# Decoder layer: self-attention, context attention, and gated MLP with packed quantized weights

A Trainium2 kernel in raw Bass, and a series of changes to it. Each change is traced through the code, then its result is given.

The kernel runs one decoder layer over four batches: self-attention, attention against a context input, and a gated MLP whose weights arrive packed with separate scales. Every engine has its own instruction stream, and counted semaphores alone order them. During setup, TensorE transposes the gate, up and down scales, ScalarE copies them into `gu_st[0]`, `gu_st[1]` and `d_st`, GpSimd multiplies each by a factor, and the sync queue stores them in the DRAM tensor `scale_t`. These staging buffers borrow memory that later phases need: `gu_st[0]` lies in the part of `X` that holds batches 2 and 3, `gu_st[1]` in `prob_t`, and `d_st` in `v_beyond`. Store semaphores therefore hold back the later writes until the stores have finished reading.

## The inputs

The reference program's inputs, by name, type and shape:

~~~text
x: float32 [4, 512, 512]
ctx_1024: float32 [4, 512, 256]
L0_attn_Wq: float32 [512, 512]
L0_attn_Wk: float32 [512, 512]
L0_attn_Wv: float32 [512, 512]
L0_attn_Wo: float32 [512, 512]
L0_xattn_Wq: float32 [128, 256]
L0_xattn_bq: float32 [128]
L0_xattn_Wk: float32 [128, 256]
L0_xattn_bk: float32 [128]
L0_ffn_gate_W_packed: int32 [4096, 256]
L0_ffn_gate_scales: float32 [4096, 16]
L0_ffn_up_W_packed: int32 [4096, 256]
L0_ffn_up_scales: float32 [4096, 16]
L0_ffn_down_W_packed: int32 [512, 2048]
L0_ffn_down_scales: float32 [512, 128]
~~~

## The kernel

This version passes the check below. Parts that the changes do not touch are left out, as marked.

~~~python
from contextlib import ExitStack
import numpy as np
import concourse.bass as bass
from concourse import mybir
F32 = mybir.dt.float32
F16 = mybir.dt.float16
I32 = mybir.dt.int32
U32 = mybir.dt.uint32
I16 = mybir.dt.int16
U8 = mybir.dt.uint8
ALU = mybir.AluOpType
ACT = mybir.ActivationFunctionType
AX = mybir.AxisListType
RMAX = bass.bass_isa.ReduceOp.max
P = 128
B, T, D = 4, 512, 512
HEADS, DH = 16, 32
C, DX = 256, 128
F = 4096
QBLOCK = 32
TT = T // P
KT = D // P
HG = HEADS // 4
UNITS = HG * TT
NB = F // 256
HALF = 768
EPS = 1e-5
XS = 2.0 ** 11
QS = 2.0 ** -18
AS = 2.0 ** 14
TOP = 127 + 12
CAP = 127 + 60
LUT = 2.0 ** 14
NEG = -3.0e38
WEIGHTS = ("q", "k", "v", "o")
SG, SU, SD = 4, 5, 6
class Steps:
    def __init__(self, eng, sem, base, per):
        self.eng, self.sem, self.base, self.per, self.k = eng, sem, base, per, 0
    def mark(self, ins):
        ins.then_inc(self.sem, 1)
        self.k += 1
    def settle(self):
        self.eng.wait_ge(self.sem, self.base + self.k)
    def end(self):
        assert self.k == self.per, (self.k, self.per)
def decoder_layer(nc, x, ctx_1024, Wq, Wk, Wv, Wo, xWq, xbq, xWk, xbk, gate_p, gate_s, up_p, up_s, down_p, down_s, out):
    with ExitStack() as ctx:
        def sem(name):
            return ctx.enter_context(nc.semaphore(name))
        def psum(name, shape, dt):
            return ctx.enter_context(nc.psum_tensor(name, shape, dt))
        def keep(name, shape, dt):
            return ctx.enter_context(nc.sbuf_tensor(name, shape, dt))
        packed_t = nc.dram_tensor("packed_t", (2 * NB, P, HALF), I16, kind="Internal").ap()
        scale_t = nc.dram_tensor("scale_t", (2 * NB, 8, HALF), F32, kind="Internal").ap()
        qk_dram = nc.dram_tensor("qk_dram", (2, 2, D, T), F16, kind="Internal").ap()
        xf_dram = nc.dram_tensor("xf_dram", (B, P, 2 * KT * T), F16, kind="Internal").ap()
        bank = [psum(f"bank{i}", [P, 512], F32) for i in range(8)]
        X = keep("X", [P, B * TT, D], F32)
# ... lines 61 to 63 left out
        C_EXP, C_NEXP, C_O, C_G, C_I, C_OUT, C_SG, C_SU, C_SD = (col[:, i:i + 1] for i in range(9))
        tmpc = keep("tmpc", [P, 4], F32)
        first = ExitStack()
        def sb(name, shape, dt):
            return first.enter_context(nc.sbuf_tensor(name, shape, dt))
# ... lines 69 to 75 left out
        V = sb("V", [P, TT, D], F32)
# ... lines 77 to 99 left out
        ds_in = o_raw[:, 1024:1536].rearrange("p (t k) -> p t k", t=KT)
        gu_st = [X[0:16, 2 * TT:4 * TT].rearrange("p t d -> p (t d)"),
                 prob_t[0:16].rearrange("p a j t -> p (a j t)")]
        d_st = v_beyond[:, 0]
        xw = v_beyond[:, 1].rearrange("p (i c) -> p i c", i=2)
        most = sb("most", [P, 7], F32)
        most_all = sb("most_all", [P, 7], F32)
        expo = sb("expo", [P, 2, 7], I32)
        pk_in = sb("pk_in", [P, 6, C], I32)
        pk_16 = sb("pk_16", [P, 6, C], F16)
        pk_t = sb("pk_t", [P, 2, HALF], I16)
        st6 = sb("st6", [P, TT, 6], F32)
        mv = sb("mv", [P, TT, 2], F32)
        var = sb("var", [P, TT], F32)
        rs = sb("rs", [P, 2, TT], F32)
        rsi = sb("rsi", [P, TT], I32)
        mx = sb("mx", [P, 2, 4], F32)
        nmx = sb("nmx", [P, 2, 4], F32)
        x_nm = sb("x_nm", [P, 4], F32)
        x_den = sb("x_den", [P, 4], F32)
        x_rden = sb("x_rden", [P, 4], F32)
        first.close()
        second = ExitStack()
        def sb2(name, shape, dt):
            return second.enter_context(nc.sbuf_tensor(name, shape, dt))
        ring = sb2("ring", [P, 8, 2, 2, HALF], F16)
        pk_in2 = sb2("pk_in2", [P, 2, HALF], I16)
        sc_in = sb2("sc_in", [P, 2, HALF], F32)
        bits = sb2("bits", [P, HALF // 2], U32)
        codes = sb2("codes", [P, 2, HALF // 2], U32)
        w_full = sb2("w_full", [P, 2, HALF], F32)
        xf = sb2("xf", [P, 2, 2, KT, T], F16)
        g_sb = sb2("g_sb", [P, 2, T], F32)
        sq = sb2("sq", [P, 2, T], F32)
        cube = sb2("cube", [P, 2, T], F32)
        th = sb2("th", [P, 2, T], F32)
        gel = sb2("gel", [P, 2, T], F32)
        inter = sb2("inter", [P, 2, T], F32)
        hid = sb2("hid", [P, 2, 2, T], F16)
        second.close()
        ld_w = [sem(f"ld_w{w}") for w in range(4)]
        ld_s, ld_x0, ld_x, ld_small = (sem(n) for n in ("ld_s", "ld_x0", "ld_x", "ld_small"))
        ld_ctx, ld_pk = sem("ld_ctx"), sem("ld_pk")
        const_ones, const_done = sem("const_ones"), sem("const_done")
        most_done, all_done, fac_step = sem("most_done"), sem("all_done"), sem("fac_step")
        w_hi, w_lo = sem("w_hi"), sem("w_lo")
        st_full, st_out, st_scaled = (sem(n) for n in ("st_full", "st_out", "st_scaled"))
        sg_stored, su_stored, sd_stored = (sem(n) for n in ("sg_stored", "su_stored", "sd_stored"))
        xw_full, xw_done = sem("xw_full"), sem("xw_done")
        ln_step = [sem(f"ln{i}_step") for i in range(3)]
        ln_done = [sem(f"ln{i}_done") for i in range(3)]
        spread_full = [sem(f"spread{i}_full") for i in range(3)]
        spread_hi = [sem(f"spread{i}_hi") for i in range(3)]
        spread_lo = [sem(f"spread{i}_lo") for i in range(3)]
        qkv_full, qk_hi, qk_lo, v_out = (sem(n) for n in ("qkv_full", "qk_hi", "qk_lo", "v_out"))
        vb_full, vb_out, e_zero_done, v_zero_done = (sem(n) for n in ("vb_full", "vb_out", "e_zero_done", "v_zero_done"))
        stacked = [sem(f"stacked{i}") for i in range(4)]
        s_full, max_done, shift_done, exp_done = (sem(n) for n in ("s_full", "max_done", "shift_done", "exp_done"))
        qk_in, t_full = [sem(f"qk_in{i}") for i in range(4)], sem("t_full")
        pt_act, pt_dve, av_done, o_done, o_hi, o_lo = (sem(n) for n in ("pt_act", "pt_dve", "av_done", "o_done", "o_hi", "o_lo"))
        den_done, rcol_done, r_full, rden_out = (sem(n) for n in ("den_done", "rcol_done", "r_full", "rden_out"))
        wo_full, x1_done, mix_full, x2_done = (sem(n) for n in ("wo_full", "x1_done", "mix_full", "x2_done"))
        ct_full, ct_done, qkx_full, qkx_done = (sem(n) for n in ("ct_full", "ct_done", "qkx_full", "qkx_done"))
        en_full, en_max, en_exp, en_step, att_full, att_hi, att_lo = (
            sem(n) for n in ("en_full", "en_max", "en_exp", "en_step", "att_full", "att_hi", "att_lo"))
        pk_conv, pk_full, pk_out0, pk_out1, pk_stored = (sem(n) for n in ("pk_conv", "pk_full", "pk_out0", "pk_out1", "pk_stored"))
        xf_stored = sem("xf_stored")
        in_pk, in_xf = [sem("in_pk0"), sem("in_pk1")], [sem("in_xf0"), sem("in_xf1")]
        dq_step, dq_full, dq_hi, dq_lo = (sem(n) for n in ("dq_step", "dq_full", "dq_hi", "dq_lo"))
        g_full, u_full, g_out, sq_out, cube_out, th_out = (sem(n) for n in ("g_full", "u_full", "g_out", "sq_out", "cube_out", "th_out"))
        gel_out, int_out, hid_hi, hid_lo, down_done, acc_full, acc_out = (
            sem(n) for n in ("gel_out", "int_out", "hid_hi", "hid_lo", "down_done", "acc_full", "acc_out"))
        out_stored, passed = sem("out_stored"), sem("passed")
        LN_PARTS = 2 * TT + 3 + 9 + TT
        ROWS = 4 * UNITS
        wide = [(i + 1) * P for i in range(TT)]
        def turn_slot(h):
            return h + 2 * (max(0, h - 2) // 16) + max(0, h // 4 - 1)
        def pack_slot(r, half):
            return (turn_slot(16 * r + 17) + 1 if r < HG - 1 else recip_slot(UNITS - 2) + 1) + half
        def recip_slot(u):
            return turn_slot(4 * u + 7) + 1 if u < UNITS - 1 else pack_slot(HG - 1, 1) + 1
        def turn_bank(slot):
            return bank[(4, 5, 7)[slot % 3]]
        def turn_read(n, slot):
            for u in range(UNITS):
                if slot == recip_slot(u):
                    return rden_out, n * UNITS + u + 1
                for j in range(4):
                    if slot == turn_slot(4 * u + j):
                        return (pt_act, n * 3 * UNITS + 3 * u + j + 1) if j < 3 else (pt_dve, n * UNITS + u + 1)
            r, half = next((r, half) for r in range(HG) for half in range(2) if slot == pack_slot(r, half))
            return (pk_out0, pk_out1)[half], n * (NB // B) + r + 1
        AHEAD = 3
        AT_RECIP, AT_DIVIDE, AT_OUT = 9, 12, 0
        AT_SUMS, AT_TURNED, AT_RECIPROCALS = 1, 3, 2
        def beyond_units(n, u):
            return n * HG * (TT - 1) + u // TT * (TT - 1) + min(u % TT + 1, TT - 1)
        def alone(eng, sem, value):
            eng.wait_ge(sem, value)
            eng.sem_inc(passed, 1)
        def walk(body):
            def run(eng):
                with eng.Fori(0, B - 1) as n:
                    body(n, False)
                body(B - 1, True)
            return run
        block = ctx.enter_context(nc.Block())
        @block.sync
        def _(sp):
            sp.sem_inc(xf_stored, 16)
            sp.dma_start(X[:, 0:TT, :], x[0].rearrange("(t p) d -> p t d", p=P)).then_inc(ld_x0, 16)
            for i, src in enumerate((gate_s, up_s)):
                sp.dma_start(gs_in[:, i].rearrange("p (n r) k -> p n (r k)", r=2),
                             src.rearrange("(n p r) k -> p n (r k)", p=P, r=2)).then_inc(ld_s, 16)
            sp.dma_start(ds_in[:], down_s.rearrange("(t p) k -> p t k", p=P)).then_inc(ld_s, 16)
            for w, src in enumerate((Wq, Wk, Wv, Wo)):
                sp.dma_start(w_raw[:, w], src.rearrange("(k p) n -> p k n", p=P)).then_inc(ld_w[w], 16)
            for i, (w, bv) in enumerate(((xWq, xbq), (xWk, xbk))):
                sp.dma_start(xw[:, i], w).then_inc(ld_small, 16)
                sp.dma_start(xb[:, i:i + 1], bv.rearrange("(p a) -> p a", a=1)).then_inc(ld_small, 16)
            def load_x(b):
                sp.dma_start(X[:, b * TT:(b + 1) * TT, :], x[b].rearrange("(t p) d -> p t d", p=P)).then_inc(ld_x, 16)
            def load_ctx(n):
                if not isinstance(n, int) or n > 0:
                    sp.wait_ge(ct_full, n * 2)
                sp.dma_start(c_in[:], ctx_1024[n].rearrange("(t p) c -> p t c", p=P) if isinstance(n, int)
                             else ctx_1024[bass.ds(n, 1)].rearrange("a (t p) c -> p (a t) c", p=P)).then_inc(ld_ctx, 16)
            def stack_heads(n, groups):
                def fetch(g):
                    c, which = g // 2, g % 2
                    sp.wait_ge(qk_in[g % 4], n * 32 + 16 * (g // 4) + 16)
                    for part in range(4):
                        hl = part % 2 if which == 0 else part // 2
                        sp.dma_start(stack[32 * part:32 * part + 32, which, 4 * c:4 * c + 4, :],
                                     qk_dram[which, hl, P * c:P * c + P, :].rearrange("(j d) t -> d j t", d=DH)).then_inc(stacked[g % 4], 16)
                for g in groups:
                    c, which = g // 2, g % 2
                    sp.wait_ge(qk_lo, n * 2 * HG + g + 1)
                    sp.dma_start(qk_dram[which, :, P * c:P * c + P, :].rearrange("a p t -> p a t"), qk[:, g % 4]).then_inc(qk_in[g % 4], 16)
                    if g > groups[0]:
                        fetch(g - 1)
                fetch(groups[-1])
            load_ctx(0)
            load_x(1)
            def store_scales(i):
                sp.wait_ge(st_scaled, 2 - i)
                for kk in range(2):
                    hb, piece = (0, kk) if i == 0 else (kk, 2 * (1 - kk))
                    dst = scale_t.rearrange("(n a) k c -> k n a c", a=2)[:, :, hb, 256 * piece:256 * piece + 256]
                    sp.dma_start(dst, gu_st[i][8 * kk:8 * kk + 8, :].rearrange("k (n c) -> k n c", n=NB)).then_inc((sg_stored, su_stored)[i], 16)
            sp.wait_ge(w_lo, 4)
            stack_heads(0, (0, 1, 2, 3))
            store_scales(1)
            stack_heads(0, (4, 5, 6, 7))
            store_scales(0)
            sp.wait_ge(sg_stored, 16 * 2)
            for b in range(2, B):
                load_x(b)
            sp.wait_ge(st_scaled, 3)
            for nb in range(NB):
                sp.dma_start(scale_t[2 * nb + 1, :, 256:768], d_st[8 * nb:8 * nb + 8, :]).then_inc(sd_stored, 16)
            def load_half(hb, slot, ready):
                sp.dma_start(pk_in2[:, slot], packed_t[bass.ds(hb, 1)].rearrange("a p c -> p (a c)")).then_inc(in_pk[ready], 16)
                rows = scale_t[bass.ds(hb, 1)]
                sp.dma_start(sc_in[:, slot], bass.AP(rows.tensor, rows.offset, [[HALF, 8], [0, 16], [1, HALF]])).then_inc(in_pk[ready], 16)
            def load_xf(b, slot, ready):
                sp.dma_start(xf[:, slot].rearrange("p a k t -> p (a k t)"),
                             xf_dram[bass.ds(b, 1)].rearrange("a p c -> p (a c)")).then_inc(in_xf[ready], 16)
            def store_xf(n):
                sp.wait_ge(spread_lo[2], (n + 1) * KT)
                sp.dma_start(xf_dram[bass.ds(n, 1)].rearrange("a p c -> p (a c)"),
                             o_t[:].rearrange("p a k t -> p (a k t)")).then_inc(xf_stored, 16)
            def load_packed(nb):
                for i, src in enumerate((gate_p, up_p)):
                    rows = src.rearrange("(n p r) w -> n p r w", p=P, r=2)
                    sp.dma_start(pk_in[:, 2 * i:2 * i + 2, :], rows[bass.ds(nb, 1)].rearrange("a p r w -> p (a r) w")).then_inc(ld_pk, 16)
                cols = down_p.rearrange("(t p) (n w) -> n p t w", p=P, w=P)
                sp.dma_start(pk_in[:, 4:6, :].rearrange("p a (b w) -> p (a b) w", w=P),
                             cols[bass.ds(nb, 1)].rearrange("a p t w -> p (a t) w")).then_inc(ld_pk, 16)
            def body(n, last):
                first_nb = n * (NB // B)
                load_packed(first_nb)
                if not last:
                    load_ctx(n + 1)
                else:
                    sp.wait_ge(sd_stored, 16 * NB)
                    sp.wait_ge(v_out, B * TT)
                    load_half(0, 0, 0)
                    load_half(1, 1, 1)
                for r in range(NB // B):
                    nb = first_nb + r
                    if r + 1 < NB // B:
                        sp.wait_ge(pk_conv, 6 * nb + 6)
                        load_packed(nb + 1)
                    sp.wait_ge(pk_out0, nb + 1)
# ... lines 296 to 298 left out
                    if last and r == 1:
                        sp.wait_ge(dq_full, 1)
                        load_half(2, 0, 0)
                sp.wait_ge(pk_stored, 32 * (first_nb + NB // B))
                if not last:
                    stack_heads(n + 1, range(2 * HG))
# ... lines 305 to 312 left out
            def mlp_loads(i2, odd, dequant, nxt):
                it = 2 * i2 + odd
                if dequant:
                    sp.wait_ge(dq_full, it + 3)
                    load_half(it + 4, odd, odd)
                if nxt:
                    if not isinstance(it, int) or it > 0:
                        sp.wait_ge(down_done, 4 * it - 1 + 1)
                    load_xf((it + 1) % B, 1 - odd, 1 - odd)
            def store(it):
                sp.wait_ge(acc_out, it + 1)
                sp.dma_start(out[it % B].rearrange("(t p) d -> p t d", p=P), X[:, (it % B) * TT:(it % B + 1) * TT, :]).then_inc(out_stored, 16)
            mlp_loads(0, 0, True, True)
            store_xf(B - 1)
            sp.wait_ge(xf_stored, 16 * B + 16)
            mlp_loads(0, 1, True, True)
            with sp.Fori(1, 14) as i2:
                mlp_loads(i2, 0, True, True)
                mlp_loads(i2, 1, True, True)
            for it in range(28, 32):
                mlp_loads(it // 2, it % 2, False, it < 31)
                if it > 28:
                    store(it - 1)
            store(31)
            sp.wait_ge(out_stored, 16 * B)
        @block.gpsimd
        def _(pool):
            nc.gpsimd.memset(ones[:], 1.0).then_inc(const_ones, 1)
            pool.wait_ge(const_ones, 1)
            nc.gpsimd.affine_select(out=mask[:], in_=ones[:], compare_op=ALU.is_ge, fill=0.0, base=3 * P,
                                    pattern=[[-1, T]], channel_multiplier=1).then_inc(const_done, 1)
            nc.gpsimd.affine_select(out=ident[:], in_=ones[:, 0:P], compare_op=ALU.is_equal, fill=0.0, base=0,
                                    pattern=[[-1, P]], channel_multiplier=1).then_inc(const_done, 1)
            nc.gpsimd.affine_select(out=ident16[:], in_=ones[:, 0:P], compare_op=ALU.is_equal, fill=0.0, base=0,
                                    pattern=[[-1, P]], channel_multiplier=1).then_inc(const_done, 1)
            pool.wait_ge(most_done, 7)
            nc.gpsimd.partition_all_reduce(most_all[:], most[:], P, RMAX).then_inc(all_done, 1)
            pool.wait_ge(fac_step, FAC_STEPS)
            pool.wait_ge(st_out, 17)
            for scales, factor in ((gu_st[1], C_SU[0:16]), (gu_st[0], C_SG[0:16]), (d_st[:], C_SD)):
                nc.gpsimd.tensor_scalar(scales, scales, factor, None, ALU.mult).then_inc(st_scaled, 1)
            def dequant_part(hb, part):
                what, nib = part // 2, part % 2
                if part == 0:
                    pool.wait_ge(dq_step, hb * 6 + 6)
                    if hb > 0:
                        pool.wait_ge(dq_lo, hb)
                full, head, tail = w_full[:, nib], ring[:, hb, 0, nib], ring[:, hb, 1, nib]
                if what == 0:
                    ins, done = nc.gpsimd.tensor_tensor(full, codes[:, nib].bitcast(F16), sc_in[:, hb % 2], ALU.mult), dq_full
                elif what == 1:
                    pool.wait_ge(dq_full, hb + 1)
                    ins, done = nc.gpsimd.tensor_copy(head, full), dq_hi
                else:
                    pool.wait_ge(dq_hi, hb + 1)
                    ins, done = nc.gpsimd.tensor_tensor(tail, full, head, ALU.subtract), dq_lo
                if nib == 1:
                    ins.then_inc(done, 1)
            def convert(nb, r, a):
                if a == 0:
                    if r > 0:
                        pool.wait_ge(pk_full, 2 * nb)
                    alone(pool, ld_pk, (nb + 1) * 48)
                nc.gpsimd.tensor_copy(pk_16[:, a], pk_in[:, a].bitcast(U8).rearrange("p (c four) -> p c four", four=4)[:, :, 0]).then_inc(pk_conv, 1)
            def masked_values(n, u):
                hg, i = u // TT, u % TT
                if u >= 2:
                    pool.wait_ge(av_done, n * UNITS + u - 1)
                if u == 0:
                    pool.wait_ge(vb_out, n * (TT - 1) + TT - 1)
                pool.wait_ge(e_zero_done, beyond_units(n, u))
                nc.gpsimd.tensor_tensor(v_zero[:, u % 2].rearrange("p (j d) -> p j d", j=4),
                                        v_beyond[:, i, P * hg:P * hg + P].rearrange("p (j d) -> p j d", j=4),
                                        e_zero[:, u % 2, :].unsqueeze(2).to_broadcast([P, 4, DH]), ALU.mult).then_inc(v_zero_done, 1)
            def out_tail(n, hg):
                pool.wait_ge(o_hi, n * HG + hg + 1)
                nc.gpsimd.tensor_tensor(o_t[:, 1, hg, :], o_sum[:], o_t[:, 0, hg, :], ALU.subtract).then_inc(o_lo, 1)
            beside = {4: (0, 0), 5: (0, 1), 8: (0, 2), 9: (0, 3), 12: (0, 4), 13: (0, 5)}
            def body(n, last):
                for u in range(UNITS):
# ... lines 393 to 397 left out
                    if i > 1:
                        for a in range(3 * i - 6, 3 * i - 3):
                            convert(n * (NB // B) + r, r, a)
                    if last and u in beside:
                        dequant_part(*beside[u])
# ... lines 403 to 408 left out
        def _(pe):
            def three(o, lhs, rhs, first, stop):
                pe.matmul(o, lhs(0), rhs(0), start=first, stop=False)
                pe.matmul(o, lhs(0), rhs(1), start=False, stop=False)
                return pe.matmul(o, lhs(1), rhs(0), start=False, stop=stop)
            def spread(st, n, banks):
                for k in range(KT):
                    for t in range(TT):
                        if st < 2:
                            src = xn[:, t, P * k:P * k + P]
                        else:
                            src = xn[:, t, 256 * (k // 2) + k % 2:256 * (k // 2) + 256:2]
                        mm = pe.transpose(bank[banks + k][:, P * t:P * t + P], src, ident[:])
                    mm.then_inc(spread_full[st], 1)
# ... lines 423 to 478 left out
            def recips(n, u):
                slot = recip_slot(u)
                pe.wait_ge(*turn_read(n, slot - 3))
                pe.wait_ge(rcol_done, n * UNITS + u + 1)
                for j in range(4):
                    mm = pe.matmul(turn_bank(slot)[32 * j:32 * j + 32, 0:P], r_col[:, u % 2, j:j + 1].to_broadcast([P, DH]), ident[:], start=True, stop=True)
                mm.then_inc(r_full, 1)
            def out_proj(n):
                pe.wait_ge(o_lo, n * HG + HG)
                pe.wait_ge(pk_out0, (n + 1) * (NB // B))
                pe.wait_ge(pk_out1, (n + 1) * (NB // B))
                for t in range(TT):
                    for k in range(KT):
                        mm = three(bank[4 + t][:], lambda a: o_t[:, a, k, P * t:P * t + P], lambda a: w_split[:, 3, a, k, :], k == 0, k == KT - 1)
                    mm.then_inc(wo_full, 1)
            def mix(n):
                pe.wait_ge(spread_lo[1], n * KT + KT)
                pe.wait_ge(att_lo, n * KT + KT)
                for t in range(TT):
                    for k in range(KT):
                        mm = three(bank[4 + t][:], lambda a: o_t[:, a, k, P * t:P * t + P], lambda a: att_t[:, a, k, :], k == 0, k == KT - 1)
                    mm.then_inc(mix_full, 1)
            def context_in(n):
                pe.wait_ge(ld_ctx, n * 16 + 16)
                for cc in range(2):
                    for t in range(TT):
                        mm = pe.transpose(bank[4 + cc][:, P * t:P * t + P], c_in[:, t, P * cc:P * cc + P], ident[:])
                    mm.then_inc(ct_full, 1)
            def context_qk(n):
                pe.wait_ge(ct_done, n * 2 + 2)
                for i in range(2):
                    for cc in range(2):
                        mm = pe.matmul(bank[6 + i][:], xw_t[:, cc, i, :], c_t[:, cc, :], start=(cc == 0), stop=(cc == 1))
                    mm.then_inc(qkx_full, 1)
            def value_sum(n, m):
                if m == 0:
                    pe.wait_ge(v_out, n * TT + TT)
                else:
                    pe.wait_ge(vb_out, n * (TT - 1) + m)
                pe.matmul(bank[3][:], mask[:, 0:P], V[:, TT - 1 - m, :], start=True, stop=True).then_inc(vb_full, 1)
            def energies(n):
                pe.wait_ge(qkx_done, n * 2 + 2)
                for m in range(TT):
                    pe.matmul(bank[4 + m][:], qk_x[:, 0, P * m:P * m + P], qk_x[:, 1, :], start=True, stop=True).then_inc(en_full, 1)
            def context_out(n, pieces):
                pe.wait_ge(en_step, n * 5 + 5)
                for k in pieces:
                    for m in range(TT):
                        mm = pe.transpose(bank[4 + k][:, P * m:P * m + P], e_p[:, m, P * k:P * k + P], ident[:])
                    mm.then_inc(att_full, 1)
            def repack(n, r):
                nb = n * (NB // B) + r
                pe.wait_ge(pk_conv, 6 * nb + 6)
                for half in range(2):
# ... lines 533 to 540 left out
            def gate_up(it, par, s):
# ... lines 542 to 547 left out
                for which in range(2):
# ... lines 549 to 552 left out
                    for k in range(KT):
                        kk, nib = k // 2, k % 2
                        if which == 0:
                            off, at = 0, 256 * kk
                        else:
                            off, at = (0, 512) if kk == 0 else (1, 0)
                        slot = g4 + 2 * nbl + off
                        def w(a):
                            if isinstance(slot, int):
                                return ring[:, slot, a, nib, at + P * r:at + P * r + P]
                            return ring[:, bass.ds(slot, 1), a, nib, at + P * r:at + P * r + P].rearrange("p a c -> p (a c)")
# ... lines 564 to 572 left out
                def w(a):
                    if isinstance(slot, int):
                        return ring[:, slot, a, r, 256:768]
                    return ring[:, bass.ds(slot, 1), a, r, 256:768].rearrange("p a c -> p (a c)")
# ... lines 577 to 588 left out
            def turn_scales():
                for g in range(17):
                    if g >= 4:
                        pe.wait_ge(st_out, g - 3)
                    for e in range(4):
                        o = bank[4 + g % 4][0:16, P * e:P * e + P] if g < 16 else bank[4][:, P * e:P * e + P]
                        mm = pe.transpose(o, gs_in[:, g // 8, 4 * (g % 8) + e, :] if g < 16 else ds_in[:, e, :], ident[:])
                    mm.then_inc(st_full, 1)
            def turn_context_weights():
                pe.wait_ge(ld_small, 64)
                pe.wait_ge(st_out, 17)
                for cc in range(2):
                    for i in range(2):
                        mm = pe.transpose(bank[5][:, 256 * cc + P * i:256 * cc + P * i + P], xw[:, i, P * cc:P * cc + P], ident[:])
                mm.then_inc(xw_full, 1)
# ... lines 604 to 693 left out
        def _(act):
            def spread_heads(st, n, banks):
                dst = xt if st == 0 else o_t
                for k in range(KT):
                    act.wait_ge(spread_full[st], n * KT + k + 1)
                    nc.scalar.activation(dst[:, 0, k, :], bank[banks + k][:], ACT.Copy, scale=XS).then_inc(spread_hi[st], 1)
            def qkv_heads(n, groups):
                for g in groups:
# ... lines 702 to 708 left out
                    else:
                        nc.scalar.copy(V[:, g - 8, :], bank[g % 4][:]).then_inc(v_out, 1)
            def exp(n, u, j):
                i = u % TT
                act.wait_ge(shift_done, n * ROWS + 4 * u + j + 1)
                if u >= 2:
                    act.wait_ge(t_full, n * ROWS + 4 * (u - 2) + j + 1)
                nc.scalar.activation(prob[:, u % 2, j, 0:wide[i]], bank[j][:, 0:wide[i]], ACT.Exp,
                                     bias=nmx[:, u % 2, j:j + 1], accum_out=den[:, u % 2, j:j + 1]).then_inc(exp_done, 1)
            def exp_zero(n, u):
                if u >= 2:
                    act.wait_ge(den_done, beyond_units(n, u - 2))
                    act.wait_ge(v_zero_done, beyond_units(n, u - 2))
                act.wait_ge(shift_done, n * ROWS + 4 * u + 4)
                nc.scalar.activation(e_zero[:, u % 2, :], nmx[:, u % 2, :], ACT.Exp).then_inc(e_zero_done, 1)
            def turned(n, u, j):
                i = u % TT
                act.wait_ge(t_full, n * ROWS + 4 * u + j + 1)
                if u >= 2:
                    act.wait_ge(av_done, n * UNITS + u - 1)
                nc.scalar.copy(prob_t[:, u % 2, j, 0:wide[i]], turn_bank(turn_slot(4 * u + j))[:, 0:wide[i]]).then_inc(pt_act, 1)
            def recip_out(n, u):
                act.wait_ge(r_full, n * UNITS + u + 1)
                if u >= 2:
                    act.wait_ge(o_done, n * UNITS + u - 1)
                nc.scalar.copy(r_den[:, u % 2, :], turn_bank(recip_slot(u))[:, 0:P]).then_inc(rden_out, 1)
            def out_head(n, hg):
                act.wait_ge(o_done, n * UNITS + 4 * hg + 4)
                if hg == 0:
                    act.wait_ge(xf_stored, n * 16 + 16)
                nc.scalar.copy(o_t[:, 0, hg, :], o_sum[:]).then_inc(o_hi, 1)
            def repacked(n, r):
                nb = n * (NB // B) + r
                act.wait_ge(pk_full, 2 * nb + 1)
                if r > 0:
                    act.wait_ge(pk_stored, 32 * nb)
                nc.scalar.copy(pk_t[:, 0], turn_bank(pack_slot(r, 0))[:].bitcast(F16)[:, 0:HALF]).then_inc(pk_out0, 1)
            def context_in(n):
                if isinstance(n, int) and n == 0:
                    act.wait_ge(su_stored, 16 * 2)
                for cc in range(2):
                    act.wait_ge(ct_full, n * 2 + cc + 1)
                    nc.scalar.copy(c_t[:, cc, :], bank[4 + cc][:]).then_inc(ct_done, 1)
            def context_qk(n):
                for i in range(2):
                    act.wait_ge(qkx_full, n * 2 + i + 1)
                    nc.scalar.activation(qk_x[:, i, :], bank[6 + i][:], ACT.Identity, bias=xb[:, i:i + 1]).then_inc(qkx_done, 1)
            def energy_exp(n):
                for m in range(TT):
                    act.wait_ge(en_max, n * TT + m + 1)
                    nc.scalar.activation(e_p[:, m, :], bank[4 + m][:], ACT.Exp, bias=x_nm[:, m:m + 1],
                                         accum_out=x_den[:, m:m + 1]).then_inc(en_exp, 1)
            def value_sum_out(n):
                if isinstance(n, int) and n == 0:
                    act.wait_ge(sd_stored, 16 * NB)
                act.wait_ge(vb_full, n * (TT - 1) + 1)
                nc.scalar.copy(v_beyond[:, TT - 2, :], bank[3][:]).then_inc(vb_out, 1)
            def context_heads(n):
                for k in range(KT):
                    act.wait_ge(att_full, n * KT + k + 1)
                    nc.scalar.copy(att_t[:, 0, k, :], bank[4 + k][:]).then_inc(att_hi, 1)
            def dequant(hb, slot):
                act.wait_ge(dq_full, hb + 1)
                nc.scalar.copy(ring[:, slot, 0] if isinstance(slot, int) else ring[:, bass.ds(slot, 1), 0].rearrange("p a b c -> p (a b) c"),
                               w_full[:]).then_inc(dq_hi, 1)
            def gate(it, s):
                q = s % 2
                step = 4 * it + s
                early = isinstance(it, int) and it == 0 and s < 2
                act.wait_ge(g_full, step + 1)
                if not early:
                    act.wait_ge(gel_out, step - 1)
                nc.scalar.activation(g_sb[:, q], bank[2 * q][:], ACT.Copy, scale=C_G).then_inc(g_out, 1)
                if not early:
                    act.wait_ge(cube_out, step - 1)
                nc.scalar.activation(sq[:, q], bank[2 * q][:], ACT.Square, scale=C_G).then_inc(sq_out, 1)
                act.wait_ge(cube_out, step + 1)
                nc.scalar.activation(th[:, q], cube[:, q], ACT.Tanh, scale=GELU_A * GELU_B).then_inc(th_out, 1)
                act.wait_ge(int_out, step + 1)
# ... lines 788 to 815 left out
            for g in range(17):
                act.wait_ge(st_full, g + 1)
                dst, src = (gu_st[g // 8][:, 512 * (g % 8):512 * (g % 8) + 512], bank[4 + g % 4][0:16, :]) if g < 16 else (d_st[:], bank[4][:])
                nc.scalar.copy(dst, src).then_inc(st_out, 1)
            spread_heads(0, 0, 0)
            act.wait_ge(xw_full, 1)
# ... lines 822 to 883 left out
        def _(dve):
# ... lines 885 to 915 left out
            def norm(st, n):
                for part in range(LN_PARTS):
                    norm_part(st, n, part)
            def spread_tails(st, n, banks):
                dst = xt if st == 0 else o_t
                for k in range(KT):
                    dve.wait_ge(spread_hi[st], n * KT + k + 1)
                    nc.vector.scalar_tensor_tensor(dst[:, 1, k, :], bank[banks + k][:], XS, dst[:, 0, k, :],
                                                   ALU.mult, ALU.subtract).then_inc(spread_lo[st], 1)
            def qkv_tails(n, groups):
                for g in groups:
                    dve.wait_ge(qk_hi, n * 8 + g + 1)
                    nc.vector.scalar_tensor_tensor(qk[:, g % 4, 1, :], bank[g % 4][:], QS, qk[:, g % 4, 0, :],
                                                   ALU.mult, ALU.subtract).then_inc(qk_lo, 1)
            def row_max(n, u, j):
                i = u % TT
                alone(dve, s_full, n * ROWS + 4 * u + j + 1)
                nc.vector.tensor_tensor_reduce(out=bank[j][:, 0:wide[i]], in0=bank[j][:, 0:wide[i]],
                                               in1=mask[:, P * (3 - i):P * (3 - i) + wide[i]], scale=C_EXP,
                                               scalar=0.0 if i < TT - 1 else NEG, op0=ALU.mult, op1=ALU.max,
                                               accum_out=mx[:, u % 2, j:j + 1]).then_inc(max_done, 1)
            def shift(n, u, j):
                dve.wait_ge(max_done, n * ROWS + 4 * u + j + 1)
                nc.vector.tensor_scalar(nmx[:, u % 2, j:j + 1], mx[:, u % 2, j:j + 1], -1.0, None, ALU.mult).then_inc(shift_done, 1)
            def turned(n, u):
                i = u % TT
                dve.wait_ge(t_full, n * ROWS + 4 * u + 4)
                if u >= 2:
                    dve.wait_ge(av_done, n * UNITS + u - 1)
                nc.vector.tensor_copy(prob_t[:, u % 2, 3, 0:wide[i]], turn_bank(turn_slot(4 * u + 3))[:, 0:wide[i]]).then_inc(pt_dve, 1)
            def all_tokens(n, u):
                i = u % TT
                if i < TT - 1:
                    dve.wait_ge(exp_done, n * ROWS + 4 * u + 4)
                    dve.wait_ge(e_zero_done, beyond_units(n, u))
                    nc.vector.scalar_tensor_tensor(den_all[:, u % 2, :], e_zero[:, u % 2, :], float(T - wide[i]), den[:, u % 2, :],
                                                   ALU.mult, ALU.add).then_inc(den_done, 1)
            def reciprocals(n, u):
                if u % TT < TT - 1:
                    dve.wait_ge(den_done, beyond_units(n, u))
                    sums = den_all
                else:
                    dve.wait_ge(exp_done, n * ROWS + 4 * u + 4)
                    sums = den
                nc.vector.reciprocal(r_col[:, u % 2, :], sums[:, u % 2, :]).then_inc(rcol_done, 1)
# ... lines 961 to 969 left out
            def out_tail(n, hg):
                dve.wait_ge(o_hi, n * HG + hg + 1)
                nc.vector.tensor_tensor(o_t[:, 1, hg, :], o_sum[:], o_t[:, 0, hg, :], ALU.subtract).then_inc(o_lo, 1)
            def repacked(n, r):
                nb = n * (NB // B) + r
                dve.wait_ge(pk_full, 2 * nb + 2)
                if r > 0:
                    dve.wait_ge(pk_stored, 32 * nb)
                nc.vector.tensor_copy(pk_t[:, 1], turn_bank(pack_slot(r, 1))[:].bitcast(F16)[:, 0:HALF]).then_inc(pk_out1, 1)
            def residual(n, full, banks, factor, done):
                for t in range(TT):
                    dve.wait_ge(full, n * TT + t + 1)
                    at = n * TT + t
                    xv = X[:, at, :] if isinstance(at, int) else X[:, bass.ds(at, 1), :].rearrange("p a d -> p (a d)")
                    nc.vector.scalar_tensor_tensor(xv, bank[banks + t][:], factor, xv, ALU.mult, ALU.add).then_inc(done, 1)
                alone(dve, done, n * TT + TT)
            def context(n):
# ... lines 987 to 994 left out
            def value_sum_out(n, m):
                dve.wait_ge(vb_full, n * (TT - 1) + m + 1)
                dve.wait_ge(vb_out, n * (TT - 1) + m)
                nc.vector.tensor_tensor(v_beyond[:, TT - 2 - m, :], bank[3][:], v_beyond[:, TT - 1 - m, :], ALU.add).then_inc(vb_out, 1)
            def context_tails(n, pieces):
                for k in pieces:
                    dve.wait_ge(att_hi, n * KT + k + 1)
                    nc.vector.tensor_tensor(att_t[:, 1, k, :], bank[4 + k][:], att_t[:, 0, k, :], ALU.subtract).then_inc(att_lo, 1)
# ... lines 1003 to 1109 left out
            steps.settle()
            def pair(dst, a, s, b):
                steps.mark(nc.vector.scalar_tensor_tensor(dst, a, s, b, ALU.mult, ALU.mult))
            def one(dst, a, s):
                steps.mark(nc.vector.tensor_scalar(dst, a, s, None, ALU.mult))
            f = lambda i: fac[:, i:i + 1]
            r = lambda i: ifac[:, i:i + 1]
# ... lines 1117 to 1121 left out
            pair(tmpc[:, 0:1], r(SG), 2.0 ** 34, r(SU))
            one(C_SG, f(SG), LUT)
            one(C_SU, f(SU), LUT)
            one(C_SD, f(SD), LUT)
            steps.settle()
            steps.mark(nc.vector.tensor_tensor(C_OUT, tmpc[:, 0:1], r(SD), ALU.mult))
# ... lines 1128 to 1173 left out
            def add_out(it):
                dve.wait_ge(down_done, 4 * it + 4)
                for t in range(TT):
                    at = (it % B) * TT + t
                    xv = X[:, at, :] if isinstance(at, int) else X[:, bass.ds(at, 1), :].rearrange("p a d -> p (a d)")
                    ins = nc.vector.scalar_tensor_tensor(xv, bank[4 + t][:], C_OUT, xv, ALU.mult, ALU.add)
                ins.then_inc(acc_out, 1)
# ... lines 1181 to 1211 left out
FAC_STEPS = 6 + 10
GELU_A = 0.7978845608028654
GELU_B = 0.044715
_INS = ["x", "ctx_1024", "L0_attn_Wq", "L0_attn_Wk", "L0_attn_Wv", "L0_attn_Wo", "L0_xattn_Wq", "L0_xattn_bq",
        "L0_xattn_Wk", "L0_xattn_bk", "L0_ffn_gate_W_packed", "L0_ffn_gate_scales", "L0_ffn_up_W_packed",
        "L0_ffn_up_scales", "L0_ffn_down_W_packed", "L0_ffn_down_scales"]
_OUTS = [((4, 512, 512), "float32")]
def kernel(**inputs):
# ... lines 1220 to 1225 left out
    for name in _INS:
        a = _np.ascontiguousarray(inputs[name])
        arrays[f"in_{name}_dram"] = a
        args.append(nc.dram_tensor(f"in_{name}_dram", a.shape, _mybir.dt.from_np(a.dtype), kind="ExternalInput").ap())
    for i, (shape, dtype) in enumerate(_OUTS):
        dt = _mybir.dt.from_np(_np.dtype(dtype))
        args.append(nc.dram_tensor(f"out_{i}_dram", shape, dt, kind="ExternalOutput").ap())
# ... lines 1233 to 1237 left out
~~~

## The check

Each version is built for the chip and then run in the instruction-level simulator with its race detector on. The run must end, and the outputs must be finite and agree with the reference within bounds. A version can fail by a data race (a PSUM bank conflict among them), a semaphore race, a deadlock, NaN or inf, wrong values, a read of memory that it has not written, or a refusal by the build. The simulator fills memory that was never written with NaN and refuses most reads of bytes that still belong to an earlier tile.

## Change 1, to the kernel above

~~~diff
--- before.py
+++ after.py
@@ -143,8 +143,7 @@
         const_ones, const_done = sem("const_ones"), sem("const_done")
         most_done, all_done, fac_step = sem("most_done"), sem("all_done"), sem("fac_step")
         w_hi, w_lo = sem("w_hi"), sem("w_lo")
-        st_full, st_out, st_scaled = (sem(n) for n in ("st_full", "st_out", "st_scaled"))
-        sg_stored, su_stored, sd_stored = (sem(n) for n in ("sg_stored", "su_stored", "sd_stored"))
+        st_full, st_out, st_scaled, st_stored, sd_stored = (sem(n) for n in ("st_full", "st_out", "st_scaled", "st_stored", "sd_stored"))
         xw_full, xw_done = sem("xw_full"), sem("xw_done")
         ln_step = [sem(f"ln{i}_step") for i in range(3)]
         ln_done = [sem(f"ln{i}_done") for i in range(3)]
@@ -247,13 +246,13 @@
                 for kk in range(2):
                     hb, piece = (0, kk) if i == 0 else (kk, 2 * (1 - kk))
                     dst = scale_t.rearrange("(n a) k c -> k n a c", a=2)[:, :, hb, 256 * piece:256 * piece + 256]
-                    sp.dma_start(dst, gu_st[i][8 * kk:8 * kk + 8, :].rearrange("k (n c) -> k n c", n=NB)).then_inc((sg_stored, su_stored)[i], 16)
+                    sp.dma_start(dst, gu_st[i][8 * kk:8 * kk + 8, :].rearrange("k (n c) -> k n c", n=NB)).then_inc(st_stored, 16)
             sp.wait_ge(w_lo, 4)
             stack_heads(0, (0, 1, 2, 3))
+            store_scales(0)
             store_scales(1)
             stack_heads(0, (4, 5, 6, 7))
-            store_scales(0)
-            sp.wait_ge(sg_stored, 16 * 2)
+            sp.wait_ge(st_stored, 16 * 4)
             for b in range(2, B):
                 load_x(b)
             sp.wait_ge(st_scaled, 3)
@@ -349,7 +348,7 @@
             nc.gpsimd.partition_all_reduce(most_all[:], most[:], P, RMAX).then_inc(all_done, 1)
             pool.wait_ge(fac_step, FAC_STEPS)
             pool.wait_ge(st_out, 17)
-            for scales, factor in ((gu_st[1], C_SU[0:16]), (gu_st[0], C_SG[0:16]), (d_st[:], C_SD)):
+            for scales, factor in ((gu_st[0], C_SG[0:16]), (gu_st[1], C_SU[0:16]), (d_st[:], C_SD)):
                 nc.gpsimd.tensor_scalar(scales, scales, factor, None, ALU.mult).then_inc(st_scaled, 1)
             def dequant_part(hb, part):
                 what, nib = part // 2, part % 2
@@ -745,7 +744,7 @@
                 nc.scalar.copy(pk_t[:, 0], turn_bank(pack_slot(r, 0))[:].bitcast(F16)[:, 0:HALF]).then_inc(pk_out0, 1)
             def context_in(n):
                 if isinstance(n, int) and n == 0:
-                    act.wait_ge(su_stored, 16 * 2)
+                    act.wait_ge(st_stored, 16 * 4)
                 for cc in range(2):
                     act.wait_ge(ct_full, n * 2 + cc + 1)
                     nc.scalar.copy(c_t[:, cc, :], bank[4 + cc][:]).then_inc(ct_done, 1)
~~~

The change scales and stores the gate scales before the up scales, issues both pairs of stores between the two `stack_heads` calls, and counts them on a single semaphore, `st_stored`. Two things are to be checked: whether each `store_scales` read of `gu_st[i]` follows that buffer's scaling under the wait `2 - i`, and whether `st_stored` at 64 precedes every overwrite of `gu_st[0]` and `gu_st[1]`.

The gpsimd loop now takes `gu_st[0]`, `gu_st[1]`, then `d_st`, and each pass adds one to `st_scaled`. The sync queue calls `store_scales(0)` first, and `sp.wait_ge(st_scaled, 2 - i)` asks it for 2. Both buffers lie on partitions 0 to 15; by the Trainium skill's page GPSIMD Engine Reference, one core serves those and finishes its share before the next instruction. A count of 2 thus means both are scaled. `store_scales(1)` asks for only 1, but stands behind the wait for 2 on the same queue.

Four stores add 16 each to `st_stored`, so 64 is the full total and needs all four. `sp.wait_ge(st_stored, 16 * 4)` precedes `load_x(2)` and `load_x(3)`, which overwrite `gu_st[0]`. For `gu_st[1]`, ScalarE's wait sits where it asked for 32 on `su_stored`, and 64 includes those same two stores, so everything behind that line stays behind them. All four stores are issued before `stack_heads(0, (4, 5, 6, 7))`, so 64 needs no later head group.

Verdict: it passes the check.

Result: the version passed the check.

## Change 2, on top of change 1

~~~diff
--- before.py
+++ after.py
@@ -242,7 +242,7 @@
             load_ctx(0)
             load_x(1)
             def store_scales(i):
-                sp.wait_ge(st_scaled, 2 - i)
+                sp.wait_ge(st_scaled, i + 1)
                 for kk in range(2):
                     hb, piece = (0, kk) if i == 0 else (kk, 2 * (1 - kk))
                     dst = scale_t.rearrange("(n a) k c -> k n a c", a=2)[:, :, hb, 256 * piece:256 * piece + 256]
~~~

The change makes `store_scales(i)` wait for `st_scaled` to reach `i + 1` instead of `2 - i`. Two things are to be checked: whether the count each call waits for implies that the scaling of its `gu_st[i]` has completed, and whether the `st_stored` waits still keep later writes to `gu_st[0]` and `gu_st[1]` behind all four stores.

In the version it starts from, the gpsimd loop scales `gu_st[0]`, then `gu_st[1]`, then `d_st`, adding one to `st_scaled` each time. Partitions 0 to 15 belong to one GpSimd core, which takes its instructions in order, so the counts rise in loop order. `store_scales(0)` now waits for 1, the increment attached to the scaling of `gu_st[0]`. `store_scales(1)` waits for 2, which the scaling of `gu_st[1]` supplies. Each count names the buffer that the call reads, without help from the call order.

The two calls issue two stores each, and each store adds 16 to `st_stored`, giving 64 in all. Since 64 is the whole total, it is reached only when every store has landed. `sp.wait_ge(st_stored, 16 * 4)` stands ahead of `load_x(2)` and `load_x(3)`, whose destination holds `gu_st[0]`. `act.wait_ge(st_stored, 16 * 4)` in `context_in` holds ScalarE until both reads of `gu_st[1]`, that is `prob_t[0:16]`, are over. An earlier start of the first pair changes neither wait.

Verdict: it passes the check.

Result: the version passed the check.

## Change 3, to the kernel above

~~~diff
--- before.py
+++ after.py
@@ -243,7 +243,7 @@
             load_ctx(0)
             load_x(1)
             def store_scales(i):
-                sp.wait_ge(st_scaled, 2 - i)
+                sp.wait_ge(st_scaled, i + 1)
                 for kk in range(2):
                     hb, piece = (0, kk) if i == 0 else (kk, 2 * (1 - kk))
                     dst = scale_t.rearrange("(n a) k c -> k n a c", a=2)[:, :, hb, 256 * piece:256 * piece + 256]
~~~

The change makes `store_scales(i)` wait for `st_scaled` to reach `i + 1` instead of `2 - i`. Two things are to be checked: whether `store_scales(0)`, waiting for a count of one, reads `gu_st[0]` only after its scaling has completed, and whether `st_scaled` can reach two while the sync queue waits in `store_scales(1)` ahead of the second `stack_heads` call.

The gpsimd loop scales `gu_st[1]` first, `gu_st[0]` second and `d_st` third, adding one to `st_scaled` each time. `store_scales(0)` now waits for 1, which alone speaks only of `gu_st[1]`. The sync queue, however, calls `store_scales(1)` earlier, and that call now waits for 2. Both buffers lie on partitions 0 to 15, served by a single core that, as the Trainium skill's page GPSIMD Engine Reference states, finishes its share of one instruction before the next. Having passed 2, the queue is behind both scalings, and every later read of `gu_st[0]` is too.

Ahead of the loop, GpSimd waits on `const_ones`, `most_done`, `fac_step` and `st_out`; inside the loop stands only `nc.gpsimd.tensor_scalar(scales, scales, factor, None, ALU.mult).then_inc(st_scaled, 1)`. The kernel already waits for 1 at this point of the sync queue, so those four semaphores are satisfied without the second `stack_heads` call. Going from 1 to 2 takes one more GpSimd instruction with no wait of its own, so the count arrives and the queue moves on.

Verdict: it passes the check.

Result: the version passed the check.
